# A change to a kernel

A Trainium2 kernel in Tile for eight cores. Each change is traced through the code before it is run; then its result is given, and at the end why.

## The inputs

From the reference program:

~~~python
kernel_name = 'mk_adj_resnorm_d2_adj_512_904aca'
~~~

The reference program's inputs, by name, type and shape, before any split over the cores:

~~~text
x: bfloat16 [128, 128, 512]
adj: bfloat16 [128, 128]
L0_gnn_Wq: bfloat16 [512, 512]
L0_gnn_bq: bfloat16 [512]
L0_gnn_Wk: bfloat16 [512, 512]
L0_gnn_bk: bfloat16 [512]
L0_gnn_Wv: bfloat16 [512, 512]
L0_gnn_bv: bfloat16 [512]
L0_gnn_Wo: bfloat16 [512, 512]
L0_gnn_bo: bfloat16 [512]
L1_gnn_Wq: bfloat16 [512, 512]
L1_gnn_bq: bfloat16 [512]
L1_gnn_Wk: bfloat16 [512, 512]
L1_gnn_bk: bfloat16 [512]
L1_gnn_Wv: bfloat16 [512, 512]
L1_gnn_bv: bfloat16 [512]
~~~

## The kernel

This version passes the check below.

~~~python
from contextlib import ExitStack
import concourse.bass as bass
from concourse import mybir
from concourse.libnrt import PhysicalAddress, get_dma_mask_from_physical, logical_to_physical_core_id
from concourse.masks import make_identity
AF = mybir.ActivationFunctionType
ALU = mybir.AluOpType
BF = mybir.dt.bfloat16
F32 = mybir.dt.float32
POOL = mybir.EngineType.Pool
SP = mybir.EngineType.SP
NB = 16
PHASES = [(0, 0, 4), (0, 4, 4), (1, 0, 4), (0, 8, 4), (1, 4, 4), (0, 12, 4), (1, 8, 4), (1, 12, 2), (1, 14, 1), (1, 15, 1)]
PIECES = [(0, 2), (2, 2), (4, 2), (6, 2), (8, 2), (10, 2), (12, 2), (14, 1), (15, 1)]
NSB = 8
LAT = 180
SELF = {"PE": 0, "ACT": 125, "DVE": 125, "POOL": 60}
def input_shard_spec():
    return {"x": (("core_a", "core_b", "hbm"), None, None)}
def rank0_of(arm):
    base = arm.logical - arm.logical % 8
    return logical_to_physical_core_id(base, arm.node_id_4)
class Op:
    __slots__ = ("eng", "dur", "fn", "deps", "acq", "rel", "prio", "start", "end", "ready", "seq")
class Planner:
    def __init__(self, pools):
        self.ops = []
        self.pools = pools
        self.slot_of = {}
        self.multi = {}
    def op(self, eng, dur, fn, deps=(), acq=(), rel=(), prio=0.0, ready=0.0):
        o = Op()
        o.eng, o.dur, o.fn, o.deps, o.acq, o.rel, o.prio = eng, dur, fn, [d for d in deps if d], acq, rel, prio
        o.start = o.end = None
        o.ready = ready
        o.seq = len(self.ops)
        self.ops.append(o)
        return o
    def release_after(self, key, ops):
        self.multi[key] = list(ops)
    def plan(self):
        free = {p: [(0.0, i) for i in range(n)] for p, n in self.pools.items()}
        pool_of = {}
        eng_free = {}
        todo = {}
        for o in self.ops:
            todo.setdefault(o.eng, []).append(o)
            eng_free[o.eng] = 0.0
        for v in todo.values():
            v.sort(key=lambda o: (o.prio, o.seq))
        order = []
        left = len(self.ops)
        while left:
            best = None
            for e, lst in todo.items():
                cands = []
                for o in lst[:200]:
                    t = max(eng_free[e], o.ready)
                    ok = True
                    for d in o.deps:
                        if d.end is None:
                            ok = False
                            break
                        t = max(t, d.end + (SELF[e] if d.eng == e else LAT))
                    if not ok:
                        continue
                    need = {}
                    for p, k in o.acq:
                        need[p] = need.get(p, 0) + 1
                    for p, n in need.items():
                        if len(free[p]) < n:
                            ok = False
                            break
                        t = max(t, sorted(free[p])[n - 1][0])
                    if ok:
                        cands.append((t, o))
                if not cands:
                    continue
                tmin = min(c[0] for c in cands)
                pick = min((c for c in cands if c[0] <= tmin + 30), key=lambda c: (c[1].prio, c[1].seq))
                if best is None or pick[0] < best[0]:
                    best = pick
            if best is None:
                raise RuntimeError("planner deadlock")
            t, o = best
            o.start, o.end = t, t + o.dur
            eng_free[o.eng] = o.end
            for p, k in o.acq:
                free[p].sort()
                _, s = free[p].pop(0)
                self.slot_of[k] = s
                pool_of[k] = p
            for k in o.rel:
                free[pool_of[k]].append((o.end + LAT, self.slot_of[k]))
            for k in [k for k, v in self.multi.items() if o in v]:
                if all(x.end is not None for x in self.multi[k]):
                    free[pool_of[k]].append((max(x.end for x in self.multi.pop(k)) + LAT, self.slot_of[k]))
            todo[o.eng].remove(o)
            order.append(o)
            left -= 1
        return sorted(order, key=lambda o: (o.start, o.seq))
def kernel(tc, ins, outs):
    nc = tc.nc
    out = outs[0]
    with ExitStack() as es:
        cpool = es.enter_context(tc.tile_pool(name="const", bufs=1))
        ppool = es.enter_context(tc.psum_pool(name="ps", bufs=1))
        recv = []
        for k, (i0, n) in enumerate(PIECES):
            if i0 < NB - NSB:
                recv.append(nc.dram_tensor(f"recv{k}", [7, 128, n, 512], BF)[:, :, :, :].rearrange("r p i d -> p r i d"))
            else:
                recv.append(cpool.tile([128, 7, n, 512], BF, name=f"recv{k}")[:])
        cc = es.enter_context(tc.collective(replica_groups=[list(range(8))], shared_outs=recv, sems=len(PIECES)))
        def sb(name, shape, dt=BF):
            return cpool.tile(shape, dt, name=name)
        xs = sb("xs", [128, NB, 512])
        W = {}
        for l in range(2):
            for n in ("Wq", "Wk", "Wv") + (("Wo",) if l == 0 else ()):
                W[l, n] = sb(f"w{l}{n}", [128, 4, 512])
        def load_w(l, n, eng):
            eng.dma_start(out=W[l, n][:], in_=ins[f"L{l}_gnn_{n}"][:, :].rearrange("(c p) n -> p c n", p=128))
        def load_x(i, n, eng):
            eng.dma_start(out=xs[:, i:i + n, :], in_=ins["x"][i:i + n].rearrange("b p d -> p b d"))
        adj = sb("adj", [128, 128])
        bcol = sb("bcol", [128, 3, 4])
        bo_b = sb("bo_b", [128, 512])
        bv1_b = sb("bv1_b", [128, 512])
        wz = sb("wz", [128, 512])
        nc.vector.memset(wz[:], 0.0)
        def load_b(i, n):
            nc.sync.dma_start(out=bcol[:, i, :], in_=ins[n][:].rearrange("(c p) -> p c", p=128))
        load_x(0, 1, nc.sync)
        for c in range(4):
            nc.sync.dma_start(out=W[0, "Wv"][:, c, :], in_=ins["L0_gnn_Wv"][c * 128:(c + 1) * 128, :])
        load_x(1, 1, nc.sync)
        load_x(2, 1, nc.sync)
        load_x(3, 1, nc.sync)
        load_b(0, "L0_gnn_bq")
        load_w(0, "Wq", nc.sync)
        load_w(0, "Wk", nc.scalar)
        nc.scalar.dma_start(out=adj[:], in_=ins["adj"][:, :])
        load_b(2, "L0_gnn_bv")
        load_w(0, "Wo", nc.sync)
        load_x(4, 4, nc.sync)
        nc.sync.dma_start(out=bo_b[:], in_=ins["L0_gnn_bo"][:].unsqueeze(0).broadcast_to([128, 512]))
        load_b(1, "L1_gnn_bq")
        nc.sync.dma_start(out=bv1_b[:], in_=ins["L1_gnn_bv"][:].unsqueeze(0).broadcast_to([128, 512]))
        for n in ("Wq", "Wk", "Wv"):
            load_w(1, n, nc.sync)
        load_x(8, 4, nc.sync)
        load_x(12, 4, nc.sync)
        nc.scalar.preload_act_table_set("natural_log_exp_and_others")
        ident = sb("ident", [128, 128])
        make_identity(nc, ident[:])
        bqs = sb("bqs", [128, 2, 4], F32)
        eps = sb("eps", [128, 1], F32)
        nc.gpsimd.memset(eps[:], 1e-5)
        RI = sb("RI", [128, 2 * NB, 8], F32)
        bvw = sb("bvw", [128, 4, 128])
        c0 = sb("c0", [128, 512])
        mk = [sb(f"mk{l}", [128, 128]) for l in range(2)]
        adjT = sb("adjT", [128, 128])
        NV = 14
        SH = {
            "pj": (2, lambda i: ppool.tile([128, 512], F32, name=f"pj{i}")),
            "S": (3, lambda i: ppool.tile([128, 4, 128], F32, name=f"S{i}")),
            "tp": (1, lambda i: ppool.tile([128, 4, 128], BF, name=f"tp{i}")),
            "U": (2, lambda i: ppool.tile([128, 4, 65], F32, name=f"U{i}")),
            "xT": (3, lambda i: sb(f"xT{i}", [128, 4, 512])),
            "QT": (3, lambda i: sb(f"QT{i}", [128, 4, 512])),
            "KT": (3, lambda i: sb(f"KT{i}", [128, 4, 512])),
            "v": (NV, lambda i: sb(f"v{i}", [128, 8, 65])),
            "P": (4, lambda i: sb(f"P{i}", [128, 4, 128])),
            "PM": (4, lambda i: sb(f"PM{i}", [128, 4, 128])),
            "O": (3, lambda i: sb(f"O{i}", [128, 512])),
            "OT": (2, lambda i: sb(f"OT{i}", [128, 4, 128])),
            "xc": (6, lambda i: sb(f"xc{i}", [128, 512])),
            "y": (3, lambda i: sb(f"y{i}", [128, 512])),
            "st": (4, lambda i: sb(f"st{i}", [128, 12], F32)),
        }
        tiles = {p: [mk_(i) for i in range(n)] for p, (n, mk_) in SH.items()}
        for v in tiles["v"]:
            nc.gpsimd.memset(v[:, :, 64:65], 1.0)
        P = Planner({p: n for p, (n, _) in SH.items()})
        def T(*key):
            return tiles[key[0]][P.slot_of[key]]
        def A(*key):
            return (key[0], key)
        def warm(n):
            t = T("pj", "warm")
            for _ in range(n):
                nc.tensor.matmul(t[:], lhsT=wz[:, 0:128], rhs=wz[:], start=True, stop=True)
        warm_op = P.op("PE", 2600, lambda: warm(6), acq=[A("pj", "warm")], prio=-9)
        P.op("PE", 900, lambda: warm(3), deps=[warm_op], rel=[("pj", "warm")], prio=-2.995)
        T_LOAD = {0: 2800, 1: 4500, 2: 4900, 3: 5300}
        for i in range(4, 16):
            T_LOAD[i] = 13000 if i < 8 else (20500 if i < 12 else 22000)
        T_W = {(0, "Wv"): 3700, (0, "Wq"): 7200, (0, "Wk"): 8800, (0, "Wo"): 11000, (1, "Wq"): 16000, (1, "Wk"): 17500, (1, "Wv"): 19000}
        def prep_dve():
            nc.vector.tensor_scalar_mul(bqs[:, 0, :], bcol[:, 0, :], 0.125)
        def prep_dve1():
            nc.vector.tensor_scalar_mul(bqs[:, 1, :], bcol[:, 1, :], 0.125)
        o_bqs = P.op("DVE", 100, prep_dve, prio=-2.5, ready=6000)
        P.op("DVE", 100, prep_dve1, prio=1, ready=16000)
        def prep_adj():
            t = T("tp", "adj")
            nc.tensor.transpose(t[:, 0, :], adj[:], ident[:])
        o_adjT = P.op("PE", 100, prep_adj, acq=[A("tp", "adj")], prio=-3, ready=9500)
        def prep_mask():
            t = T("tp", "adj")
            nc.vector.tensor_scalar(mk[0][:], t[:, 0, :], 1.0, None, ALU.is_equal)
            nc.vector.tensor_scalar(mk[1][:], t[:, 0, :], 0.0, None, ALU.not_equal)
        o_mask = P.op("DVE", 300, prep_mask, deps=[o_adjT], rel=[("tp", "adj")], prio=-5)
        def prep_bvw():
            nc.vector.tensor_copy(bvw[:], bcol[:, 2, :].unsqueeze(2).broadcast_to([128, 4, 128]))
        o_bvw = P.op("DVE", 400, prep_bvw, prio=0.1, ready=10000)
        def c0_pe():
            p = T("pj", "c0")
            for c in range(4):
                nc.tensor.matmul(p[:], lhsT=bvw[:, c, :], rhs=W[0, "Wo"][:, c, :], start=c == 0, stop=c == 3)
        o_c0p = P.op("PE", 1052, c0_pe, deps=[o_bvw], acq=[A("pj", "c0")], prio=0.2, ready=T_W[0, "Wo"])
        def c0_dve():
            nc.vector.tensor_tensor(c0[:], T("pj", "c0")[:], bo_b[:], ALU.add)
        o_c0 = P.op("DVE", 602, c0_dve, deps=[o_c0p], rel=[("pj", "c0")], prio=-5)
        x_ready = {}
        def plan_proj(ph, l, i0, n, base):
            N = n * 128
            xk, qk, kk = ("xT", ph), ("QT", ph), ("KT", ph)
            units = [("x", b) for b in range(n)]
            vs = [("v", b) for b in range(n)]
            if base is None:
                units += vs
            for dc in range(4):
                units += [("q", dc), ("k", dc)]
            if base is not None:
                units += vs
            ev = {}
            pes = []
            res = {"q": [], "k": [], "v": []}
            nu = len(units)
            for ui, (kind, a) in enumerate(units):
                pr = base + n * ui / nu if base is not None else -3 + 0.01 * ui
                if kind == "x":
                    tk = ("tp", "x", ph, a)
                    def f(a=a, tk=tk):
                        t = T(*tk)
                        for c in range(4):
                            nc.tensor.transpose(t[:, c, :], xs[:, i0 + a, c * 128:(c + 1) * 128], ident[:])
                    def g(a=a, tk=tk):
                        nc.vector.tensor_copy(T(*xk)[:, :, a * 128:(a + 1) * 128], T(*tk)[:])
                    o = P.op("PE", 270, f, deps=[x_ready.get(i0 + a)] if l == 1 else [warm_op], acq=[A(*tk)], prio=pr, ready=T_LOAD[i0 + a] if l == 0 else 0)
                    e = P.op("DVE", 340, g, deps=[o], acq=[A(*xk)] if a == 0 else [], rel=[tk], prio=pr - 1)
                    if a > 0:
                        e.deps.append(ev["x", 0])
                    ev["x", a] = e
                elif kind in "qk":
                    pk = ("pj", kind, ph, a)
                    w = W[l, "W" + kind]
                    def f(a=a, pk=pk, w=w):
                        p = T(*pk)
                        for c in range(4):
                            nc.tensor.matmul(p[:, 0:N], lhsT=w[:, c, a * 128:(a + 1) * 128], rhs=T(*xk)[:, c, 0:N], start=c == 0, stop=c == 3)
                    o = P.op("PE", 4 * max(N * 0.514, 66), f, deps=[ev["x", b] for b in range(n)], acq=[A(*pk)], prio=pr, ready=T_W[l, "W" + kind])
                    pes.append(o)
                    if kind == "q":
                        def g(a=a, pk=pk):
                            nc.scalar.activation(T(*qk)[:, a, 0:N], T(*pk)[:, 0:N], AF.Identity, bias=bqs[:, l, a:a + 1], scale=0.125)
                        d = 145 + N * 0.833
                        deps = [o, o_bqs]
                        key = qk
                    else:
                        def g(a=a, pk=pk):
                            nc.scalar.activation(T(*kk)[:, a, 0:N], T(*pk)[:, 0:N], AF.Copy)
                        d = 55 + N * 0.833
                        deps = [o]
                        key = kk
                    if res[kind]:
                        deps.append(res[kind][0])
                    e = P.op("ACT", d, g, deps=deps, acq=[A(*key)] if not res[kind] else [], rel=[pk], prio=pr - 1)
                    res[kind].append(e)
                else:
                    pk = ("pj", "v", ph, a)
                    vk = ("v", ph, a)
                    def f(a=a, pk=pk):
                        p = T(*pk)
                        for c in range(4):
                            nc.tensor.matmul(p[:], lhsT=T(*xk)[:, c, a * 128:(a + 1) * 128], rhs=W[l, "Wv"][:, c, :], start=c == 0, stop=c == 3)
                    def g(a=a, pk=pk, vk=vk):
                        nc.scalar.activation(T(*vk)[:, :, 0:64], T(*pk)[:].rearrange("p (h d) -> p h d", h=8), AF.Copy)
                    o = P.op("PE", 1052, f, deps=[ev["x", a]], acq=[A(*pk)], prio=pr, ready=T_W[l, "Wv"])
                    pes.append(o)
                    e = P.op("ACT", 480, g, deps=[o], acq=[A(*vk)], rel=[pk], prio=pr - 1)
                    res["v"].append(e)
            P.release_after(xk, pes)
            return res
        done_upto = [0]
        row_done = {}
        def plan_item(ph, l, i0, n, b, idx, pres):
            i = i0 + b
            it = (ph, b)
            last = b == n - 1
            ts = slice(b * 128, (b + 1) * 128)
            qk, kk, vk = ("QT", ph), ("KT", ph), ("v", ph, b)
            sk = [("S", it, t) for t in range(2)]
            def s_pe():
                for dc in range(4):
                    for t in range(2):
                        r = slice(t * 64, t * 64 + 64)
                        nc.tensor.matmul(T(*sk[t])[:, dc, :], lhsT=T(*kk)[r, dc, ts], rhs=T(*qk)[r, dc, ts], start=True, stop=True)
            o_s = P.op("PE", 480, s_pe, deps=pres["q"] + pres["k"], acq=[A(*k) for k in sk], rel=[qk, kk] if last else [], prio=idx)
            xck = ("xc", it)
            add = c0 if l == 0 else bv1_b
            def xc_pool():
                nc.gpsimd.tensor_tensor(T(*xck)[:], xs[:, i, :], add[:], ALU.add)
            o_xc = P.op("POOL", 1110, xc_pool, deps=[o_c0] if l == 0 else [x_ready[i]], acq=[A(*xck)], prio=idx, ready=T_LOAD[i])
            ok = ("O", it)
            norms = []
            for t in range(2):
                pk, mkk, uk = ("P", it, t), ("PM", it, t), ("U", it, t)
                def ex(t=t, pk=pk):
                    nc.scalar.activation(T(*pk)[:], T(*sk[t])[:], AF.Exp)
                o_e = P.op("ACT", 490, ex, deps=[o_s], acq=[A(*pk)], rel=[sk[t]], prio=idx)
                def mm(t=t, pk=pk, mkk=mkk):
                    nc.vector.tensor_tensor(T(*mkk)[:], T(*pk)[:], mk[l][:].unsqueeze(1).broadcast_to([128, 4, 128]), ALU.mult)
                o_m = P.op("DVE", 340, mm, deps=[o_e, o_mask], acq=[A(*mkk)], rel=[pk], prio=idx)
                def av(t=t, mkk=mkk, uk=uk):
                    U = T(*uk)
                    for j in range(4):
                        nc.tensor.matmul(U[:, j, :], lhsT=T(*mkk)[:, j, :], rhs=T(*vk)[:, 2 * j + t, :], start=True, stop=True)
                o_av = P.op("PE", 140, av, deps=[o_m, pres["v"][b]], acq=[A(*uk)], rel=[mkk] + ([vk] if t == 1 else []), prio=idx - 2)
                def rec(t=t, uk=uk):
                    nc.vector.reciprocal(RI[:, l * NB + i, t * 4:t * 4 + 4], T(*uk)[:, :, 64])
                o_rec = P.op("DVE", 90, rec, deps=[o_av], prio=idx - 1)
                def nrm(t=t, uk=uk):
                    U = T(*uk)
                    ri = RI[:, l * NB + i, t * 4:t * 4 + 4]
                    Ov = T(*ok)[:].rearrange("p (j t d) -> p t j d", t=2, d=64)
                    nc.vector.tensor_tensor(Ov[:, t], U[:, :, 0:64], ri.unsqueeze(2).broadcast_to([128, 4, 64]), ALU.mult)
                norms.append(P.op("DVE", 335, nrm, deps=[o_rec] + ([] if t == 0 else [norms[0]]), acq=[A(*ok)] if t == 0 else [], rel=[uk], prio=idx - 1))
            yk, stk = ("y", it), ("st", it)
            if l == 0:
                tk, otk, wk = ("tp", "o", it), ("OT", it), ("pj", "o", it)
                def ot():
                    t = T(*tk)
                    for c in range(4):
                        nc.tensor.transpose(t[:, c, :], T(*ok)[:, c * 128:(c + 1) * 128], ident[:])
                o_ot = P.op("PE", 270, ot, deps=norms, acq=[A(*tk)], rel=[ok], prio=idx - 2)
                def ote():
                    nc.vector.tensor_copy(T(*otk)[:], T(*tk)[:])
                o_ote = P.op("DVE", 340, ote, deps=[o_ot], acq=[A(*otk)], rel=[tk], prio=idx - 1)
                def wo():
                    p = T(*wk)
                    for c in range(4):
                        nc.tensor.matmul(p[:], lhsT=T(*otk)[:, c, :], rhs=W[0, "Wo"][:, c, :], start=c == 0, stop=c == 3)
                o_wo = P.op("PE", 1052, wo, deps=[o_ote], acq=[A(*wk)], rel=[otk], prio=idx - 2, ready=T_W[0, "Wo"])
                def yy():
                    nc.vector.tensor_tensor(T(*yk)[:], T(*wk)[:], T(*xck)[:], ALU.add)
                o_y = P.op("DVE", 602, yy, deps=[o_wo, o_xc], acq=[A(*yk)], rel=[wk, xck], prio=idx - 1)
            else:
                def yy():
                    nc.vector.tensor_tensor(T(*yk)[:], T(*ok)[:], T(*xck)[:], ALU.add)
                o_y = P.op("DVE", 340, yy, deps=norms + [o_xc], acq=[A(*yk)], rel=[ok, xck], prio=idx - 1)
            def bn():
                nc.vector.bn_stats(T(*stk)[:, 0:6], T(*yk)[:])
            o_bn = P.op("DVE", 602, bn, deps=[o_y], acq=[A(*stk)], prio=idx - 1)
            def bna():
                nc.vector.bn_aggr(T(*stk)[:, 6:8], T(*stk)[:, 0:6])
            o_bn = P.op("DVE", 75, bna, deps=[o_bn], prio=idx - 1)
            def rstd():
                st = T(*stk)
                nc.scalar.activation(st[:, 8:9], st[:, 7:8], AF.Ln, bias=eps[:])
                nc.scalar.activation(st[:, 9:10], st[:, 8:9], AF.Exp, scale=-0.5)
            o_r = P.op("ACT", 520, rstd, deps=[o_bn], prio=idx - 2)
            def ln():
                st = T(*stk)
                nc.vector.tensor_scalar(xs[:, i, :], T(*yk)[:], st[:, 6:7], st[:, 9:10], ALU.subtract, ALU.mult)
            o_ln = P.op("DVE", 330, ln, deps=[o_r], rel=[yk, stk], prio=idx - 1)
            if l == 0:
                x_ready[i] = o_ln
            else:
                row_done[i] = o_ln
        def store_own(i0, n):
            nc.sync.dma_start(out=out[i0:i0 + n].rearrange("b p d -> p b d"), in_=xs[:, i0:i0 + n, :])
        def rank0_take(k, incs):
            i0, n = PIECES[k]
            cc.wait_inc(cc.sems[k], incs, acquire=[recv[k]])
            for j in range(n):
                nc.sync.dma_start(out=out.rearrange("(r i) p d -> i p r d", r=8)[i0 + j][:, 1:8, :], in_=recv[k][:, :, j, :])
        def exchange(k):
            i0, n = PIECES[k]
            store_own(i0, n)
            for arm in tc.SwitchCoreId([POOL, SP]):
                rank = arm.logical % 8
                d = rank0_of(arm)
                dpa = PhysicalAddress.from_phys(d, node_id=arm.node_id_4)
                if rank == 0:
                    base = arm.logical - arm.logical % 8
                    incs = sum(bin(get_dma_mask_from_physical(logical_to_physical_core_id(base + r, arm.node_id_4), d)).count("1") for r in range(1, 8))
                    if k == 0:
                        cc.wait_entry_barrier(synchronizes=recv)
                    rank0_take(k, incs)
                else:
                    cc.remote_dma(
                        recv[k][:, rank - 1], xs[:, i0:i0 + n, :],
                        remote_sem=cc.sems[k], pid=dpa.pnc, routing_id=dpa.rid,
                        dma_engine_mask=get_dma_mask_from_physical(arm.pa.phys, d))
        pieces_at = {}
        idx = 0
        starts = []
        for (l, i0, n) in PHASES:
            starts.append(idx)
            idx += n
        pk = 0
        pend = plan_proj(0, *PHASES[0], None)
        for ph, (l, i0, n) in enumerate(PHASES):
            for b in range(n):
                plan_item(ph, l, i0, n, b, starts[ph] + b, pend)
                if l == 1:
                    while pk < len(PIECES) and PIECES[pk][0] + PIECES[pk][1] <= i0 + b + 1:
                        j0, m = PIECES[pk]
                        P.op("POOL", 800, lambda k=pk: exchange(k), deps=[row_done[j] for j in range(j0, j0 + m)], prio=starts[ph] + b)
                        pk += 1
                if b == 0:
                    npend = None
            if ph + 1 < len(PHASES):
                l2, j0, n2 = PHASES[ph + 1]
                pend = plan_proj(ph + 1, l2, j0, n2, starts[ph] + 0.3)
        order = P.plan()
        for e in ("PE", "ACT", "DVE", "POOL"):
            v = [o for o in order if o.eng == e]
            print("PLAN", e, "busy", round(sum(o.dur for o in v)), "end", round(max(o.end for o in v)))
        E = mybir.EngineType
        with tc.manual_schedule(engines={E.PE, E.Activation, E.DVE, E.Pool}):
            for o in order:
                o.fn()
~~~

## The check

Each version is built for the chip and then run in the instruction-level simulator with its race detector on. The run must end, and the outputs must be finite and agree with the reference within bounds. A version can fail by a data race, a semaphore race, a deadlock, NaN or inf, wrong values, a read of memory that it has not written, or a refusal by the build. The simulator fills memory that was never written with NaN and refuses most reads of bytes that still belong to an earlier tile. Tile gives a tile its slot at its first write; tiles of one tag take their slots in the order in which the code first writes them, while other ready work may be reordered; a deadlock over slots is found when the kernel is built.

## Change 1, to the kernel above

~~~diff
--- before.py
+++ after.py
@@ -13,10 +13,12 @@
 PHASES = [(0, 0, 4), (0, 4, 4), (1, 0, 4), (0, 8, 4), (1, 4, 4), (0, 12, 4), (1, 8, 4), (1, 12, 2), (1, 14, 1), (1, 15, 1)]
 PIECES = [(0, 2), (2, 2), (4, 2), (6, 2), (8, 2), (10, 2), (12, 2), (14, 1), (15, 1)]
 NSB = 8
+R_MIN, R_MAX = 1e-30, 1e30
 LAT = 180
+FW = 2
 SELF = {"PE": 0, "ACT": 125, "DVE": 125, "POOL": 60}
 def input_shard_spec():
-    return {"x": (("core_a", "core_b", "hbm"), None, None)}
+    return {}
 def rank0_of(arm):
     base = arm.logical - arm.logical % 8
     return logical_to_physical_core_id(base, arm.node_id_4)
@@ -110,11 +112,21 @@
             if i0 < NB - NSB:
                 recv.append(nc.dram_tensor(f"recv{k}", [7, 128, n, 512], BF)[:, :, :, :].rearrange("r p i d -> p r i d"))
             else:
-                recv.append(cpool.tile([128, 7, n, 512], BF, name=f"recv{k}")[:])
+                w = n * 512 + (FW if k == len(PIECES) - 1 else 0)
+                recv.append(cpool.tile([128, 7, w], BF, name=f"recv{k}")[:])
+        last = len(PIECES) - 1
+        nc.gpsimd.memset(recv[last][:, :, 512:512 + FW], 1.0)
         cc = es.enter_context(tc.collective(replica_groups=[list(range(8))], shared_outs=recv, sems=len(PIECES)))
         def sb(name, shape, dt=BF):
             return cpool.tile(shape, dt, name=name)
-        xs = sb("xs", [128, NB, 512])
+        xs_all = sb("xs", [128, NB * 512 + FW])
+        xs = xs_all[:, 0:NB * 512].rearrange("p (i d) -> p i d", d=512)
+        okf = xs_all[:, NB * 512:NB * 512 + 1]
+        last = len(PIECES) - 1
+        rflag = recv[last][:, :, 512:513]
+        nc.gpsimd.memset(xs_all[:, NB * 512:NB * 512 + FW], 1.0)
+        x_in = ins["x"]
+        pid = nc.sync.partition_id()
         W = {}
         for l in range(2):
             for n in ("Wq", "Wk", "Wv") + (("Wo",) if l == 0 else ()):
@@ -122,7 +134,7 @@
         def load_w(l, n, eng):
             eng.dma_start(out=W[l, n][:], in_=ins[f"L{l}_gnn_{n}"][:, :].rearrange("(c p) n -> p c n", p=128))
         def load_x(i, n, eng):
-            eng.dma_start(out=xs[:, i:i + n, :], in_=ins["x"][i:i + n].rearrange("b p d -> p b d"))
+            eng.dma_start(out=xs[:, i:i + n, :], in_=x_in[bass.ds(pid * NB + i, n)].rearrange("b p d -> p b d"))
         adj = sb("adj", [128, 128])
         bcol = sb("bcol", [128, 3, 4])
         bo_b = sb("bo_b", [128, 512])
@@ -131,9 +143,9 @@
         nc.vector.memset(wz[:], 0.0)
         def load_b(i, n):
             nc.sync.dma_start(out=bcol[:, i, :], in_=ins[n][:].rearrange("(c p) -> p c", p=128))
+        for c in range(4):
+            nc.scalar.dma_start(out=W[0, "Wv"][:, c, :], in_=ins["L0_gnn_Wv"][c * 128:(c + 1) * 128, :])
         load_x(0, 1, nc.sync)
-        for c in range(4):
-            nc.sync.dma_start(out=W[0, "Wv"][:, c, :], in_=ins["L0_gnn_Wv"][c * 128:(c + 1) * 128, :])
         load_x(1, 1, nc.sync)
         load_x(2, 1, nc.sync)
         load_x(3, 1, nc.sync)
@@ -333,6 +345,7 @@
                 def rec(t=t, uk=uk):
                     nc.vector.reciprocal(RI[:, l * NB + i, t * 4:t * 4 + 4], T(*uk)[:, :, 64])
                 o_rec = P.op("DVE", 90, rec, deps=[o_av], prio=idx - 1)
+                rec_ops.setdefault((l, i), []).append(o_rec)
                 def nrm(t=t, uk=uk):
                     U = T(*uk)
                     ri = RI[:, l * NB + i, t * 4:t * 4 + 4]
@@ -387,7 +400,8 @@
             i0, n = PIECES[k]
             cc.wait_inc(cc.sems[k], incs, acquire=[recv[k]])
             for j in range(n):
-                nc.sync.dma_start(out=out.rearrange("(r i) p d -> i p r d", r=8)[i0 + j][:, 1:8, :], in_=recv[k][:, :, j, :])
+                src = recv[k][:, :, j, :] if i0 < NB - NSB else recv[k][:, :, j * 512:(j + 1) * 512]
+                nc.sync.dma_start(out=out.rearrange("(r i) p d -> i p r d", r=8)[i0 + j][:, 1:8, :], in_=src)
         def exchange(k):
             i0, n = PIECES[k]
             store_own(i0, n)
@@ -402,11 +416,29 @@
                         cc.wait_entry_barrier(synchronizes=recv)
                     rank0_take(k, incs)
                 else:
+                    src = xs[:, i0:i0 + n, :] if i0 < NB - NSB else xs_all[:, i0 * 512:(i0 + n) * 512 + (FW if k == last else 0)]
                     cc.remote_dma(
-                        recv[k][:, rank - 1], xs[:, i0:i0 + n, :],
+                        recv[k][:, rank - 1], src,
                         remote_sem=cc.sems[k], pid=dpa.pnc, routing_id=dpa.rid,
                         dma_engine_mask=get_dma_mask_from_physical(arm.pa.phys, d))
-        pieces_at = {}
+        scr = [sb(f"scr{j}", [128, 2 * NB, 8], F32) for j in range(2)]
+        okc = sb("okc", [128, 4], F32)
+        rec_ops = {}
+        def check(dst, l, i0, n):
+            v = RI[:, l * NB + i0:l * NB + i0 + n, :]
+            a_, b_ = scr[0][:, 0:n, :], scr[1][:, 0:n, :]
+            nc.vector.tensor_scalar(a_, v, R_MIN, None, ALU.is_ge)
+            nc.vector.scalar_tensor_tensor(b_, v, R_MAX, a_, ALU.is_le, ALU.mult)
+            nc.vector.tensor_reduce(dst, b_, mybir.AxisListType.XY, ALU.min)
+        def check_adj():
+            a_, b_ = scr[0][:, 0:16, :], scr[1][:, 0:16, :]
+            v = adj[:].rearrange("p (a b) -> p a b", b=8)
+            nc.vector.tensor_scalar(a_, v, 0.0, None, ALU.is_equal)
+            nc.vector.scalar_tensor_tensor(b_, v, 1.0, a_, ALU.is_equal, ALU.add)
+            nc.vector.tensor_reduce(okc[:, 3:4], b_, mybir.AxisListType.XY, ALU.min)
+        def check_last():
+            check(okc[:, 2:3], 1, NB - 1, 1)
+            nc.vector.tensor_reduce(okf, okc[:], mybir.AxisListType.X, ALU.min)
         idx = 0
         starts = []
         for (l, i0, n) in PHASES:
@@ -417,13 +449,17 @@
         for ph, (l, i0, n) in enumerate(PHASES):
             for b in range(n):
                 plan_item(ph, l, i0, n, b, starts[ph] + b, pend)
+                if l == 1 and i0 + b == NB - 1:
+                    allrec = [o for (ll, ii), v in rec_ops.items() if (ll, ii) != (1, NB - 1) for o in v]
+                    o1 = P.op("DVE", 700, lambda: check(okc[:, 0:1], 0, 0, NB), deps=[o for (ll, ii), v in rec_ops.items() if ll == 0 for o in v], prio=starts[ph] - 3)
+                    o2 = P.op("DVE", 700, lambda: check(okc[:, 1:2], 1, 0, NB - 1), deps=allrec, prio=starts[ph] - 3)
+                    o3 = P.op("DVE", 500, check_adj, prio=6, ready=12000)
+                    o_okf = P.op("DVE", 400, check_last, deps=rec_ops[1, NB - 1] + [o1, o2, o3], prio=starts[ph] - 0.5)
                 if l == 1:
                     while pk < len(PIECES) and PIECES[pk][0] + PIECES[pk][1] <= i0 + b + 1:
                         j0, m = PIECES[pk]
-                        P.op("POOL", 800, lambda k=pk: exchange(k), deps=[row_done[j] for j in range(j0, j0 + m)], prio=starts[ph] + b)
+                        P.op("POOL", 800, lambda k=pk: exchange(k), deps=[row_done[j] for j in range(j0, j0 + m)] + ([o_okf] if pk == last else []), prio=starts[ph] + b)
                         pk += 1
-                if b == 0:
-                    npend = None
             if ph + 1 < len(PHASES):
                 l2, j0, n2 = PHASES[ph + 1]
                 pend = plan_proj(ph + 1, l2, j0, n2, starts[ph] + 0.3)
@@ -435,3 +471,78 @@
         with tc.manual_schedule(engines={E.PE, E.Activation, E.DVE, E.Pool}):
             for o in order:
                 o.fn()
+        onesf = sb("onesf", [128, 1])
+        nc.vector.memset(onesf[:], 1.0)
+        fps = tiles["U"][0]
+        nc.tensor.matmul(fps[0:1, 0, 0:7], lhsT=onesf[:], rhs=recv[last][:, :, 512], start=True, stop=True)
+        nc.tensor.matmul(fps[0:1, 0, 7:8], lhsT=onesf[:], rhs=okf, start=True, stop=True)
+        fmin = sb("fmin", [1, 2], F32)
+        nc.vector.tensor_reduce(fmin[:, 0:1], fps[0:1, 0, 0:8], mybir.AxisListType.X, ALU.min)
+        fint = sb("fint", [1, 1], mybir.dt.int32)
+        nc.vector.tensor_scalar(fint[:], fmin[:, 0:1], 127.5, None, ALU.is_lt)
+        bad = nc.values_load(fint[0:1, 0:1], min_val=0, max_val=1)
+        with tc.If(bad > 0):
+            fallback(tc, nc, ins, out, sb, tiles, W, ident, adj, bqs, c0, bv1_b, eps)
+def fallback(tc, nc, ins, out, sb, tiles, W, ident, adj, bqs, c0, bv1_b, eps):
+    masks = [sb(f"fm{l}", [128, 128]) for l in range(2)]
+    nc.vector.tensor_scalar(masks[0][:], adj[:], -1.0, 1e9, ALU.add, ALU.mult)
+    nc.vector.tensor_scalar(masks[1][:], adj[:], 0.0, -1e9, ALU.is_equal, ALU.mult)
+    xb = sb("f_xb", [128, 512])
+    xT, QT, KT = (tiles[k][0][:, :, 0:128] for k in ("xT", "QT", "KT"))
+    v = tiles["v"][0]
+    PT = sb("f_PT", [128, 8, 128])
+    Pm = sb("f_P", [128, 2, 4, 128])
+    Sm = sb("f_Sm", [128, 4, 128], F32)
+    nm = sb("f_nm", [128, 2, 4], F32)
+    O, xc, y, OT, st = (tiles[k][0] for k in ("O", "xc", "y", "OT", "st"))
+    pj, tp = tiles["pj"][0], tiles["tp"][0]
+    ri = sb("f_ri", [128, 2, 4], F32)
+    def transpose4(dst, src):
+        for c in range(4):
+            nc.tensor.transpose(tp[:, c, :], src(c), ident[:])
+        nc.vector.tensor_copy(dst, tp[:])
+    with tc.For_i(0, 8 * NB) as ib:
+        nc.sync.dma_start(out=xb[:], in_=ins["x"][bass.ds(ib, 1)].rearrange("b p d -> p (b d)"))
+        for l in range(2):
+            transpose4(xT, lambda c: xb[:, c * 128:(c + 1) * 128])
+            for wn, dst in (("Wq", QT), ("Wk", KT)):
+                for dc in range(4):
+                    for c in range(4):
+                        nc.tensor.matmul(pj[:, dc * 128:(dc + 1) * 128], lhsT=W[l, wn][:, c, dc * 128:(dc + 1) * 128], rhs=xT[:, c, :], start=c == 0, stop=c == 3)
+                for dc in range(4):
+                    if wn == "Wq":
+                        nc.scalar.activation(dst[:, dc, :], pj[:, dc * 128:(dc + 1) * 128], AF.Identity, bias=bqs[:, l, dc:dc + 1], scale=0.125)
+                    else:
+                        nc.scalar.activation(dst[:, dc, :], pj[:, dc * 128:(dc + 1) * 128], AF.Copy)
+            for c in range(4):
+                nc.tensor.matmul(pj[:], lhsT=xT[:, c, :], rhs=W[l, "Wv"][:, c, :], start=c == 0, stop=c == 3)
+            nc.scalar.activation(v[:, :, 0:64], pj[:].rearrange("p (h d) -> p h d", h=8), AF.Copy)
+            for t in range(2):
+                S = tiles["S"][t]
+                for dc in range(4):
+                    r = slice(t * 64, t * 64 + 64)
+                    nc.tensor.matmul(S[:, dc, :], lhsT=QT[r, dc, :], rhs=KT[r, dc, :], start=True, stop=True)
+                for j in range(4):
+                    nc.vector.tensor_tensor_reduce(out=Sm[:, j, :], in0=S[:, j, :], in1=masks[l][:], scale=-1.0, scalar=3.0e38, op0=ALU.add, op1=ALU.min, accum_out=nm[:, t, j:j + 1])
+                    nc.scalar.activation(Pm[:, t, j, :], Sm[:, j, :], AF.Exp, bias=nm[:, t, j:j + 1], scale=-1.0)
+                transpose4(PT[:, t * 4:t * 4 + 4, :], lambda c, t=t: Pm[:, t, c, :])
+                U = tiles["U"][t]
+                for j in range(4):
+                    nc.tensor.matmul(U[:, j, :], lhsT=PT[:, t * 4 + j, :], rhs=v[:, 2 * j + t, :], start=True, stop=True)
+                nc.vector.reciprocal(ri[:, t, :], U[:, :, 64])
+                Ov = O[:].rearrange("p (j t d) -> p t j d", t=2, d=64)
+                nc.vector.tensor_tensor(Ov[:, t], U[:, :, 0:64], ri[:, t, :].unsqueeze(2).broadcast_to([128, 4, 64]), ALU.mult)
+            nc.vector.tensor_tensor(xc[:], xb[:], (c0 if l == 0 else bv1_b)[:], ALU.add)
+            if l == 0:
+                transpose4(OT[:], lambda c: O[:, c * 128:(c + 1) * 128])
+                for c in range(4):
+                    nc.tensor.matmul(pj[:], lhsT=OT[:, c, :], rhs=W[0, "Wo"][:, c, :], start=c == 0, stop=c == 3)
+                nc.vector.tensor_tensor(y[:], pj[:], xc[:], ALU.add)
+            else:
+                nc.vector.tensor_tensor(y[:], O[:], xc[:], ALU.add)
+            nc.vector.bn_stats(st[:, 0:6], y[:])
+            nc.vector.bn_aggr(st[:, 6:8], st[:, 0:6])
+            nc.scalar.activation(st[:, 8:9], st[:, 7:8], AF.Ln, bias=eps[:])
+            nc.scalar.activation(st[:, 9:10], st[:, 8:9], AF.Exp, scale=-0.5)
+            nc.vector.tensor_scalar(xb[:], y[:], st[:, 6:7], st[:, 9:10], ALU.subtract, ALU.mult)
+        nc.sync.dma_start(out=out[bass.ds(ib, 1)].rearrange("b p d -> p (b d)"), in_=xb[:])
~~~

### Trace

1. The diff, hunk by hunk.
- Constants: `R_MIN, R_MAX`, `FW = 2`. The shard spec becomes `{}`.
- `recv`: SBUF pieces become `[128, 7, n*512]`, and the last is 514 wide with columns 512:514 preset to 1.0.
- `xs`: now a view of `xs_all` `[128, 8194]`; columns 8192:8194 are set to 1.0.
- `load_x`: reads row `pid * NB + i`. The `Wv` loads move to the scalar queue.
- `rec_ops` collects reciprocal ops. `rank0_take` and `exchange` get flat slices.
- `scr`, `okc`, `check`, `check_adj`, `check_last` and four planned DVE ops are added.
- The tail sums flags by matmul into `tiles["U"][0]`, loads a register and branches to `fallback`.

2. Does each core still see its own x? With `{}` every core has the whole x, 128 rows, as `fallback` also assumes with `tc.For_i(0, 8 * NB)`. Core 0 reads rows 0..15, core 3 row 48 first, core 7 rows 112..127; the last load is `pid*16+12` with n=4, ending at 128. All `load_x` calls pass `nc.sync`, the engine that holds `pid`. Gathering uses `arm.logical % 8`; agreement with `partition_id()` is outside the printed lines. Given the natural numbering, rank r delivers to `"(r i)"` block r.

3. Do remote shapes agree? Piece 0 goes to DRAM: `recv[0][:, rank-1]` is `[128,2,512]` and the source is `xs[:, 0:2, :]`. Piece 4, i0=8: destination `[128,1024]`, source columns 4096:5120. Piece 7: `[128,512]` from 7168:7680. Piece 8: 7680:8194, 514 columns into 514. `rank0_take` slices `j*512:(j+1)*512`, so piece 4 with j=1 gives 512:1024 and the last piece gives 0:512, leaving the flag out of the output.

4. Can the preset of `recv[last]` race with a peer's write? The Pool memset precedes `tc.collective(... shared_outs=recv ...)` in the code, so it is a recorded access to a tile handed over to the collective. Peers' writes come much later, after `wait_entry_barrier(synchronizes=recv)` on rank 0's side. How the collective forms its ready signal is not printed; the order of the code is the one that lets it cover the memset. No printed line shows the opposite.

5. Who writes the flag bytes before they are read? On ranks 1..7 the first seven flags are the memset's ones. On rank 0 the incoming rows overwrite them, and `cc.wait_inc(..., acquire=[recv[k]])` precedes the tail matmul in code. The sender's flag is `okf`: `check_last` writes it, and the last exchange has `[o_okf] if pk == last`. The emission order sorts by start, so `check_last` is emitted before that exchange.

6. The planner. `rec_ops` is assigned before `plan_item` is first called, so the closure finds it. `last` inside `plan_item` is local and boolean; `exchange` sees the outer integer 8. The new ops acquire no pool. o1 needs the layer 0 reciprocals, o2 all except (1,15), o3 nothing, `o_okf` those three and the two of row 15. Row 15's reciprocals do not depend on `o_okf`, so no cycle exists.

7. Are `RI`, `scr` and `okc` written before being read? `check(…, 0, 0, 16)` reads RI rows 0..15; `check(…, 1, 0, 15)` reads 16..30; the last reads row 31. Each row receives columns 0:4 and 4:8 from t=0 and t=1, and both ops are listed in `rec_ops`. `okc` columns 0,1,3 come from o1,o2,o3 and column 2 from `check_last`. `scr` slices match: 16, 15, 1 rows, and adj 128 = 16×8. Sharing of `scr` is between DVE instructions whose dependencies Tile tracks.

8. Are the flags one on valid data? Reciprocals of a finite, nonzero softmax sum lie inside 1e-30..1e30; an empty row would give inf and would already fail the earlier version. adj: `(v==0)+(v==1)` is 1 for binary entries. Should adj not be binary, the fallback would run instead, so its arithmetic matters: `masks[0]` is (adj-1)·1e9, masks[1] is -1e9 where adj is 0. Sm = -(S+mask), the min is -max, and `Exp` with scale -1 and that bias gives exp(S+mask-max). The transpose then feeds U with keys on partitions. This is consistent.

9. The tail. `onesf` `[128,1]` as weights and seven strided flags give fps[0,0:7]; `okf` gives column 7. Both are `start=True` in one bank: per the Trainium skill's PSUM page, clearing touches bits and not data, so the first seven sums stay. Each is 128, above 127.5, so `fint` is 0 and the branch is skipped. The U tile's last readers, the norm ops, are tracked by Tile.

10. Operand legality. `scalar_tensor_tensor` takes two SBUF tensors starting at partition 0, so the quadrant hazard is absent. `check_last` reduces fp32 to bf16 with min; that is a selection and not a sum, though whether the builder's low-precision check looks at the operation is not printed. In the fallback, `tensor_tensor_reduce` has one PSUM input, and PSUM writes by TensorE are fp32 or bf16 transposes. Its keyword signature cannot be checked here.

11. Space in bytes per partition. SBUF recv is 57344+28, xs 16388, weights 28672, and xT/QT/KT 36864. v takes 14560, the remaining rotating tiles 26816, and small constants about 6.5 KiB. New tiles: `scr` 2048, and fallback 512+1024+2048+2048+2048 plus small ones. The sum is near 197,000, below about 212,992. PSUM keeps eight banks; the fallback reuses them.

12. The fallback's own hazards. `pj` holds four groups in one bank, each finished before the next begins, so clearing does no harm. `KT`, `QT`, `v` and column 64 of `v` (ones) were written earlier. `out` stores follow earlier ones under Tile's tracking, and `bad` is 0.

13. Forecast: no fault follows from the printed lines. The riskiest new access is the memset of `recv[last]` against a peer's remote write, closed by its place before `tc.collective(... shared_outs=recv ...)` and by `wait_entry_barrier`. Next are builder checks on the bf16 min reduction and the fallback instructions. A pass is expected.

Verdict before the run: it passes the check (chance of passing: 66 in 100).

### Result

The version passed the check.

## Why change 1 passed

A near version failed with a data race:

~~~text
concourse.bass_interp.WorkerRaceCondition: Worker process crashed during simulation: 1 (exit code 1)
Worker 1 raised bass_rust.RaceCondition: Multi-core race on recv8_104: prior op issued by core 0, current op issued by core 6 (detected on core 0)
WRITE(recv8_104) without proper synchronization with prior op WRITE(recv8_104) which is core 0 Pool instruction #24, but this WRITE is only synchronized with core 0 Pool instructions through #4.
Prior Instruction I-109 :  PL Memset wait:S[DMAHOSTGEN0_88]>=16 out=[dt.bfloat16@recv8_104_set+512:[[3598, 128], [514, 7], [1, 2]]] mode=Const constant=16256  update:S[Pool_88]++1 layer=timed_kernel
[cut]
~~~

From that version to this one:

~~~diff
--- before.py
+++ after.py
@@ -115,4 +115,6 @@
                 w = n * 512 + (FW if k == len(PIECES) - 1 else 0)
                 recv.append(cpool.tile([128, 7, w], BF, name=f"recv{k}")[:])
+        last = len(PIECES) - 1
+        nc.gpsimd.memset(recv[last][:, :, 512:512 + FW], 1.0)
         cc = es.enter_context(tc.collective(replica_groups=[list(range(8))], shared_outs=recv, sems=len(PIECES)))
         def sb(name, shape, dt=BF):
@@ -123,5 +125,4 @@
         last = len(PIECES) - 1
         rflag = recv[last][:, :, 512:513]
-        nc.gpsimd.memset(recv[last][:, :, 512:512 + FW], 1.0)
         nc.gpsimd.memset(xs_all[:, NB * 512:NB * 512 + FW], 1.0)
         x_in = ins["x"]
~~~

The easiest place to break is the flag column of `recv8`. Core 0 presets it with `nc.gpsimd.memset(recv[last][:, :, 512:512 + FW], 1.0)`, and other ranks later write the same bytes remotely with `cc.remote_dma(recv[k][:, rank - 1], src, ...)`.

Here the remote write is ordered only after what the owning core did before it told its peers that its shared buffers are ready. The message shows this: core 6's write was "only synchronized with core 0 Pool instructions through #4", while the memset was Pool instruction #24, `I-109`. In the near version the memset stood after `tc.collective(... shared_outs=recv ...)`, so it lay outside that point. The current op's id is cut; it is likely the last piece's `remote_dma` from core 6.

The passing version writes the memset before `tc.collective(...)`, so the readiness given to the peers covers it. Apart from a second `last = len(PIECES) - 1`, that line's position is the whole difference. `cc.wait_entry_barrier(synchronizes=recv)` is the same in both versions, so it does not order the memset against the peers. Elapsed time orders nothing either.

The rule comes from the message and the two positions in the code. On a chip: not run.

The trace in hindsight. The forecast was right. Step 4 decided it, by the memset preceding `tc.collective`.

Step 4, "come much later, after `wait_entry_barrier(synchronizes=recv)` on rank 0's side", and step 13, "and by `wait_entry_barrier`": the near version has that same line and raced, so only the position closes it.

Step 11, "the remaining rotating tiles 26816": P, PM, O, OT, xc, y and st sum to 22,720. "about 6.5 KiB": the small constants sum to 7,484 bytes. "near 197,000": about 193,900 unpadded, still inside the limit.

Step 8, "Reciprocals of a finite, nonzero softmax sum lie inside 1e-30..1e30": too broad, since a finite, nonzero fp32 sum can lie below 1e-30 or above 1e30, which is what the new check looks for. The flags for the drawn inputs are not printed.

Steps 2, 4, 8 and 10 rested on unprinted behaviour: core numbering, the ready signal, the reduce signature and the precision check. The pass settles these for the build and simulator; the fallback's arithmetic was not shown to execute.

To carry over. When a change adds a local write to a buffer that peers later write remotely, check that this write stands before the owning core tells its peers that the buffer is ready, here before the collective that lists the buffer in `shared_outs`; a barrier wait on the owner's side that comes later did not order it here.
